# A change to a kernel

A Trainium2 kernel in Tile for eight cores. Each change is traced through the code before it is run; then its result is given, and at the end why.

## The inputs

From the reference program:

~~~python
kernel_name = 'mk_hybrid_d1_jaxref_r8_488964'
~~~

The reference program's inputs, by name, type and shape, before any split over the cores:

~~~text
L0_attn_a_x: bfloat16 [8, 256, 128]
L0_attn_a_Wq: bfloat16 [128, 128]
L0_attn_a_Wk: bfloat16 [128, 128]
L0_attn_a_Wv: bfloat16 [128, 128]
L0_attn_a_Wo: bfloat16 [128, 128]
L0_attn_a_bo: bfloat16 [128]
L0_attn_b_Wqkv: bfloat16 [384, 128]
L0_attn_b_bqkv: bfloat16 [384]
L0_attn_b_Wo: bfloat16 [128, 128]
L0_attn_b_bo: bfloat16 [128]
L0_ffn_router_w: bfloat16 [16, 128]
L0_ffn_bias: bfloat16 [16]
L0_ffn_gate_w: bfloat16 [16, 128, 128]
L0_ffn_up_w: bfloat16 [16, 128, 128]
L0_ffn_down_w: bfloat16 [16, 128, 128]
L0_ffn_sh_gate_w: bfloat16 [128, 256]
L0_ffn_sh_up_w: bfloat16 [128, 256]
L0_ffn_sh_down_w: bfloat16 [256, 128]
~~~

## The kernel

This version passes the check below. Lines that stand in the diff are not repeated here, as marked.

~~~python
import numpy as np
import concourse.bass as bass
import concourse.tile as tile
from concourse import mybir
from concourse.kernels.custom_comms.mesh import tile_mesh_allgather_device
F32 = mybir.dt.float32
BF = mybir.dt.bfloat16
HF = mybir.dt.float16
ALU = mybir.AluOpType
ACT = mybir.ActivationFunctionType
AX = mybir.AxisListType
ET = mybir.EngineType
EXPS = "natural_log_exp_and_others"
SILUS = "silu_and_others"
def input_shard_spec():
    return {"L0_attn_a_x": (("core_a", "core_b", "hbm"), None, None)}
def _consts():
    import ml_dtypes
    p = np.arange(128)
    ident = np.eye(128, dtype=np.float32)
    causal = (np.arange(64)[None, :] >= (p % 64)[:, None]).astype(np.float32)
    blk = np.zeros((128, 16, 9), np.float32)
    blk[p, p // 8, :] = 1.0
    sel = (np.arange(16)[None, :] == (p % 32)[:, None]).astype(np.float32)
    hm = (((p // 8) % 4)[:, None] == np.arange(4)[None, :]).astype(np.float32)
    er = ((p % 32)[:, None] == (8 * ((np.arange(4) + 1) % 4))[None, :]).astype(np.float32)
    bfc = np.concatenate([ident, causal, blk.reshape(128, 144), sel], axis=1).astype(ml_dtypes.bfloat16)
    fc = np.concatenate([hm, hm / np.sqrt(8.0), er], axis=1).astype(np.float32)
    return bfc, fc
def kernel(tc, ins, outs):
    nc = tc.nc
    out = outs[0]
    V, S, G, T = nc.vector, nc.scalar, nc.gpsimd, nc.tensor
    bfc_np, fc_np = _consts()
    bfc_d = nc.inline_tensor(bfc_np, name="bfc")
# ... lines 36 to 53 stand in the diff
        blk = bfc[:, 192:336]
        sel = bfc[:, 336:352]
        fcst = wp.tile([128, 12], F32, name="fcst_s")
        dma(fcst[:], fc_d[:])
# ... lines 58 to 65 stand in the diff
        dma(rb[:], ins["L0_ffn_bias"][:].unsqueeze(0).to_broadcast([128, 16]))
        gw = wp.tile([128, 18, 128], BF, name="gw")
        uw = wp.tile([128, 18, 128], BF, name="uw")
        dw = wp.tile([128, 18, 128], BF, name="dw")
# ... lines 70 to 174 stand in the diff
            qm = ap.tile([128, 4, 256], HF, name="qm")
            S.activation(rk[:], pk[:, 0:256], ACT.Relu, scale=-1.0)
            V.tensor_scalar(mq[:], pq[:, 0:256], 0.0, None, op0=ALU.min)
# ... lines 178 to 252 stand in the diff
                for j in range(4):
                    h = 4 * b + j
# ... lines 255 to 277 stand in the diff
                V.reciprocal(den[:, c, :], den[:, c, :])
                for par in range(2):
                    r = rows_of(par)
# ... lines 281 to 379 stand in the diff
                                stop=(i == 8 and k == 1),
                                skip_group_check=True,
                            )
                gs, c4, smk, sc = R["gs"], R["c4"], R["sm"], R["sc"]
                th = ap.tile([128, 2, 16], F32, name="th" + tag)
                s2 = ap.tile([128, 8, 2, 4], F32, name="s2" + tag)
                prs = ap.tile([128, 8, 6], F32, name="prs" + tag)
                m8 = ap.tile([128, 2, 8], F32, name="m8" + tag)
                e8 = ap.tile([128, 2, 8], F32, name="e8" + tag)
                wv = ap.tile([128, 2, 17], F32, name="wv" + tag)
                ws = ap.tile([128, 2], F32, name="ws" + tag)
                cT = ap.tile([128, 256], HF, name="cT" + tag)
                h_mm(0)
                u_mm(0)
# ... lines 394 to 402 stand in the diff
                    rb2[:].rearrange("p c (g a) -> p (c g) a", a=4).unsqueeze(2).to_broadcast([128, 8, 2, 4]),
                    op=ALU.add,
                )
                s2f = s2[:].rearrange("p g r a -> p g (r a)")
# ... lines 407 to 415 stand in the diff
                    V.scalar_tensor_tensor(
                        smk[:, c, 0:16].rearrange("p (g a) -> p g a", a=4),
                        gs[:, c, 0:4].unsqueeze(2).to_broadcast([128, 4, 4]),
                        m8[:, c, 1:2],
                        s2[:, 4 * c : 4 * c + 4, 0, :],
# ... lines 421 to 434 stand in the diff
                        c4[:, c, :, 0:16],
                        wv[:, c, 0:16].unsqueeze(1).to_broadcast([128, 4, 16]),
                        ws[:, c : c + 1],
                        2.5,
# ... lines 439 to 525 stand in the diff
                T.matmul(pvv[:, c * 128 : c * 128 + 128], xT[:, c * 128 : c * 128 + 128], wbT[:, 256:384], start=True, stop=True)
            kj = ap.tile([128, 4, 256], HF, name="kj")
            qj = ap.tile([128, 4, 256], HF, name="qj")
            q2 = ap.tile([128, 4, 256], HF, name="q2")
            def q_evac(j, eng):
                if eng is V:
                    V.tensor_scalar(qj[:, j, :], pq[:, 0:256], bq32[:, 0:1], hms[:, j : j + 1], op0=ALU.add, op1=ALU.mult)
                else:
                    S.activation(qj[:, j, :], pq[:, 0:256], ACT.Identity, bias=bqh[:, j : j + 1], scale=hms[:, j : j + 1])
            def k_evac(j):
                S.activation(kj[:, j, :], pk[:, 0:256], ACT.Identity, bias=bqh[:, 4 + j : 5 + j], scale=hm[:, j : j + 1])
# ... lines 537 to 577 stand in the diff
            def avb(n):
                j, b = n // 4, n % 4
                h = 4 * b + j
                for c in range(2):
                    for kt in range(2):
                        T.matmul(
                            pav[:, c * 144 + h * 9 : c * 144 + h * 9 + 9],
                            pr[n][:, kt, c * 128 : c * 128 + 128],
                            vb[:, kt, h, :],
                            start=(kt == 0),
# ... lines 588 to 617 stand in the diff
        nc.sync.dma_start(out.rearrange("r (p c) d -> p r (c d)", c=2), every[:])
~~~

## The check

Each version is built for the chip and then run in the instruction-level simulator with its race detector on. The run must end, and the outputs must be finite and agree with the reference within bounds. A version can fail by a data race, a semaphore race, a deadlock, NaN or inf, wrong values, a read of memory that it has not written, or a refusal by the build. The simulator fills memory that was never written with NaN and refuses most reads of bytes that still belong to an earlier tile. Tile gives a tile its slot at its first write; tiles of one tag take their slots in the order in which the code first writes them, while other ready work may be reordered; a deadlock over slots is found when the kernel is built.

## Change 1, to the kernel above

~~~diff
--- before.py
+++ after.py
@@ -36,18 +36,18 @@
     fc_d = nc.inline_tensor(fc_np, name="fcst")
     with tc.sbuf_pool(name="w", bufs=1) as wp, tc.sbuf_pool(name="act", bufs=1) as ap, tc.sbuf_pool(
         name="roll", bufs=4
-    ) as rp, tc.psum_pool(name="ps", bufs=8) as pp:
+    ) as rp, tc.psum_pool(name="ps", bufs=1) as pp:
         every = wp.tile([128, 8, 256], BF, name="every")
-        def bank(name, dt=F32):
-            return pp.tile([128, 512 if dt == F32 else 1024], dt, tag="bank", name=name)
+        res = pp.tile([128, 512], F32, tag="res", name="res")
+        def bank(i, name, dt=F32):
+            return pp.tile([128, 512 if dt == F32 else 1024], dt, tag=f"b{i}", name=name)
         dma = nc.sync.dma_start
         x0 = wp.tile([128, 2, 128], BF, name="x0")
         dma(x0[:], ins["L0_attn_a_x"][0].rearrange("(p c) d -> p c d", c=2))
         wa = wp.tile([128, 4, 128], BF, name="wa")
         bfc = wp.tile([128, 352], BF, name="bfc_s")
-        dma(wa[:, 1, :], ins["L0_attn_a_Wk"][:, :])
         dma(bfc[:], bfc_d[:])
-        for i, k in ((0, "Wq"), (2, "Wv"), (3, "Wo")):
+        for i, k in ((1, "Wk"), (0, "Wq"), (2, "Wv"), (3, "Wo")):
             dma(wa[:, i, :], ins["L0_attn_a_" + k][:, :])
         ident = bfc[:, 0:128]
         causal = bfc[:, 128:192]
@@ -58,8 +58,8 @@
         hm = fcst[:, 0:4]
         hms = fcst[:, 4:8]
         er = fcst[:, 8:12]
-        boa = wp.tile([128, 128], BF, name="boa")
-        dma(boa[:], ins["L0_attn_a_bo"][:].unsqueeze(0).to_broadcast([128, 128]))
+        bo = wp.tile([1, 2, 128], BF, name="bo_s")
+        dma(bo[:, 0, :], ins["L0_attn_a_bo"][:].unsqueeze(0))
         rw = wp.tile([16, 128], BF, name="rw")
         dma(rw[:], ins["L0_ffn_router_w"][:, :])
         rb = wp.tile([128, 16], BF, name="rb")
@@ -70,105 +70,120 @@
         for t, k in ((gw, "sh_gate_w"), (uw, "sh_up_w")):
             dma(t[:, 0:2, :].rearrange("p e f -> p (e f)"), ins["L0_ffn_" + k][:, :])
         dma(dw[:, 0:2, :], ins["L0_ffn_sh_down_w"].rearrange("(e d) f -> d e f", e=2))
-        for hf in range(2):
+        wb = wp.tile([128, 4, 128], BF, name="wb")
+        bqb = wp.tile([128, 4], BF, name="bqb")
+        def experts(hf):
             for t, k in ((gw, "gate_w"), (uw, "up_w"), (dw, "down_w")):
                 dma(t[:, 2 + 8 * hf : 10 + 8 * hf, :], ins["L0_ffn_" + k][8 * hf : 8 * hf + 8].rearrange("e d f -> d e f"))
-        wb = wp.tile([128, 4, 128], BF, name="wb")
+        experts(0)
         wqkv = ins["L0_attn_b_Wqkv"].rearrange("(h c d) i -> c h d i", h=16, c=3, d=8)
         bqkv = ins["L0_attn_b_bqkv"].rearrange("(h c d) -> c h d", h=16, c=3, d=8)
-        bqb = wp.tile([128, 4], BF, name="bqb")
         for c in range(3):
             dma(wb[:, c, :], wqkv[c])
             dma(bqb[:, c : c + 1], bqkv[c].unsqueeze(2))
         dma(wb[:, 3, :], ins["L0_attn_b_Wo"][:, :])
-        bob = wp.tile([128, 128], BF, name="bob")
-        dma(bob[:], ins["L0_attn_b_bo"][:].unsqueeze(0).to_broadcast([128, 128]))
+        experts(1)
+        dma(bo[:, 1, :], ins["L0_attn_b_bo"][:].unsqueeze(0))
         with tc.manual_schedule(engines={ET.PE, ET.Activation, ET.DVE, ET.Pool}):
             S.preload_act_table_set(EXPS)
+            zer = wp.tile([128, 256], HF, name="zer")
+            G.memset(zer[:], 0.0)
             eps = wp.tile([128, 1], F32, name="eps")
             G.memset(eps[:], 1e-5)
-            zer = wp.tile([128, 128], HF, name="zer")
-            G.memset(zer[:], 0.0)
+            one1 = wp.tile([1, 128], BF, name="one1")
+            G.memset(one1[:], 1.0)
             va = wp.tile([128, 2, 16, 9], HF, name="va")
             G.memset(va[:], 1.0)
+            identh = wp.tile([128, 128], HF, name="identh")
             vb = wp.tile([128, 2, 16, 9], HF, name="vb")
-            G.memset(vb[:], 1.0)
             Mj = [wp.tile([128, 2, 128], HF, name=f"M{j}") for j in range(4)]
-            for j in range(4):
-                G.memset(Mj[j][:], 0.0)
             rt = {}
-            for tag in "bd":
-                rt[tag] = dict(
-                    gs=ap.tile([128, 2, 8], F32, name="gs" + tag),
-                    c4=ap.tile([128, 2, 4, 32], HF, name="c4" + tag),
-                    sm=ap.tile([128, 2, 17], F32, name="smk" + tag),
-                    sc=ap.tile([128, 2, 17], F32, name="sc" + tag),
-                )
-                G.memset(rt[tag]["gs"][:], -1e30)
-                G.memset(rt[tag]["c4"][:], 0.0)
-                G.memset(rt[tag]["sm"][:], 1e30)
-                G.memset(rt[tag]["sc"][:], 2e-20)
-            identh = wp.tile([128, 128], HF, name="identh")
-            G.tensor_copy(identh[:], ident)
-            def ln_stats(x, st, mv, c):
-                V.bn_stats(st[:, c, :], x[:, c, :])
-                V.bn_aggr(mv[:, c, :], st[:, c, :])
-            def ln_tiles(tag):
-                return dict(
-                    st=ap.tile([128, 2, 6], F32, name="st" + tag),
-                    mv=ap.tile([128, 2, 2], F32, name="mv" + tag),
-                    rs=ap.tile([128, 2], F32, name="rs" + tag),
-                    xn=ap.tile([128, 2, 128], HF, name="xn" + tag),
-                    xT=ap.tile([128, 256], HF, name="xT" + tag),
-                )
-            def ln_rest(x, L, natural=False):
-                mv, rs, xn, xT = L["mv"], L["rs"], L["xn"], L["xT"]
+            def warm(n, w=256):
+                for _ in range(n):
+                    T.matmul(res[:, 512 - w : 512], zer[:, 0:128], zer[:, 0:w], start=True, stop=True, skip_group_check=True)
+            def late_memsets():
+                G.memset(vb[:], 1.0)
+                for j in range(4):
+                    G.memset(Mj[j][:], 0.0)
+                for tag in "bd":
+                    rt[tag] = dict(
+                        gs=ap.tile([128, 2, 8], F32, name="gs" + tag),
+                        c4=ap.tile([128, 2, 4, 32], HF, name="c4" + tag),
+                        sm=ap.tile([128, 2, 17], F32, name="smk" + tag),
+                        sc=ap.tile([128, 2, 17], F32, name="sc" + tag),
+                    )
+                    G.memset(rt[tag]["gs"][:], -1e30)
+                    G.memset(rt[tag]["c4"][:], 0.0)
+                    G.memset(rt[tag]["sm"][:], 1e30)
+                    G.memset(rt[tag]["sc"][:], 2e-20)
+            def layernorm(x, tag, banks, natural=False, mid=None, post=None, fill=(0, 0, 0)):
+                st = ap.tile([128, 2, 6], F32, name="st" + tag)
+                mv = ap.tile([128, 2, 2], F32, name="mv" + tag)
+                rs = ap.tile([128, 2], F32, name="rs" + tag)
+                xc = ap.tile([128, 2, 128], HF, name="xc" + tag)
+                xn = ap.tile([128, 2, 128], HF, name="xn" + tag)
+                xT = ap.tile([128, 256], HF, name="xT" + tag)
+                for c in range(2):
+                    V.bn_stats(st[:, c, :], x[c])
+                for c in range(2):
+                    V.bn_aggr(mv[:, c, :], st[:, c, :])
                 S.activation(rs[:], mv[:, :, 1], ACT.Ln, bias=eps[:])
                 S.activation(rs[:], rs[:], ACT.Exp, scale=-0.5)
-                pt = [bank("xt0", HF), bank("xt1", HF)]
-                for c in range(2):
-                    V.tensor_scalar(xn[:, c, :], x[:, c, :], mv[:, c, 0:1], rs[:, c : c + 1], op0=ALU.subtract, op1=ALU.mult)
+                if post is not None:
+                    post()
+                for c in range(2):
+                    V.tensor_scalar(xc[:, c, :], x[c], mv[:, c, 0:1], None, op0=ALU.subtract)
+                if mid is not None:
+                    mid()
+                warm(fill[0])
+                pt = [bank(banks[c], f"xt{c}", HF) for c in range(2)]
+                for c in range(2):
+                    V.tensor_scalar(xn[:, c, :], xc[:, c, :], rs[:, c : c + 1], None, op0=ALU.mult)
                     T.transpose(pt[c][:, 0:128], xn[:, c, :], identh[:])
-                dst = [
-                    (xT[:].rearrange("p (t c) -> p c t", c=2)[:, c, :] if natural else xT[:, c * 128 : c * 128 + 128])
-                    for c in range(2)
-                ]
-                V.tensor_copy(dst[0], pt[0][:, 0:128])
-                S.copy(dst[1], pt[1][:, 0:128])
+                    warm(fill[1 + c])
+                for c in range(2):
+                    dst = xT[:].rearrange("p (t c) -> p c t", c=2)[:, c, :] if natural else xT[:, c * 128 : c * 128 + 128]
+                    V.tensor_copy(dst, pt[c][:, 0:128])
                 return xT
-            La = ln_tiles("a")
-            for c in range(2):
-                V.bn_stats(La["st"][:, c, :], x0[:, c, :])
-            for c in range(2):
-                V.bn_aggr(La["mv"][:, c, :], La["st"][:, c, :])
+            resc = [res[:, 0:128], res[:, 128:256]]
             waT = wp.tile([128, 512], BF, name="waT")
-            pw = [bank(f"pw{i}", BF) for i in range(2)]
-            for n, i in enumerate((1, 0, 2)):
-                T.transpose(pw[n // 2][:, (n % 2) * 128 : (n % 2) * 128 + 128], wa[:, i, :], ident)
-            xT = ln_rest(x0, La, natural=True)
-            V.tensor_copy(waT[:, 128:256], pw[0][:, 0:128])
-            V.tensor_copy(waT[:, 0:128], pw[0][:, 128:256])
-            S.copy(waT[:, 256:384], pw[1][:, 0:128])
-            pk, pq = bank("pk"), bank("pq")
+            warm(8)
+            pw = bank(1, "pw", BF)
+            def wa_t(i):
+                T.transpose(pw[:, i * 128 : i * 128 + 128], wa[:, i, :], ident)
+            def a_mid():
+                G.tensor_copy(identh[:], ident)
+                wa_t(1)
+                wa_t(0)
+                wa_t(2)
+                T.matmul(res[:, 0:256], ident, x0[:].rearrange("p c d -> p (c d)"), start=True, stop=False, skip_group_check=True)
+                S.copy(waT[:, 128:256], pw[:, 128:256])
+            xT = layernorm([x0[:, 0, :], x0[:, 1, :]], "a", (2, 3), natural=True, mid=a_mid, fill=(2, 1, 1))
+            S.copy(waT[:, 0:128], pw[:, 0:128])
+            S.copy(waT[:, 256:384], pw[:, 256:384])
+            pk, pq, pvv = bank(4, "pk"), bank(5, "pq"), bank(6, "pv")
             T.matmul(pk[:, 0:256], waT[:, 128:256], xT[:], start=True, stop=True)
             T.matmul(pq[:, 0:256], waT[:, 0:128], xT[:], start=True, stop=True)
-            pkv = bank("pkv")
-            for c in range(2):
-                T.matmul(pkv[:, c * 256 : c * 256 + 256], xT[:, c * 128 : c * 128 + 128], waT[:, 128:384], start=True, stop=True)
-            pwo = bank("pwo", BF)
-            T.transpose(pwo[:, 0:128], wa[:, 3, :], ident)
-            xb = ap.tile([128, 2, 128], F32, name="xb1")
-            G.tensor_tensor(xb[:], x0[:], boa[:].unsqueeze(1).to_broadcast([128, 2, 128]), op=ALU.add)
+            for c in range(2):
+                T.matmul(pvv[:, c * 128 : c * 128 + 128], xT[:, c * 128 : c * 128 + 128], waT[:, 256:384], start=True, stop=True)
+            wa_t(3)
+            T.matmul(
+                res[:, 0:256].rearrange("p (c d) -> p c d", c=2),
+                one1[:],
+                bo[:, 0:1, :].to_broadcast([1, 2, 128]),
+                start=False,
+                stop=False,
+                skip_group_check=True,
+            )
+            warm(2)
+            late_memsets()
             rb2 = wp.tile([128, 2, 16], F32, name="rb2")
             for c in range(2):
                 G.tensor_scalar(rb2[:, c, :], rb[:], 2.0, 3.0, op0=ALU.mult, op1=ALU.add)
-            pkv3 = pkv[:].rearrange("p (c f) -> p c f", c=2)
             rk = ap.tile([128, 256], HF, name="rk")
             ek = ap.tile([128, 256], HF, name="ek")
             mq = ap.tile([128, 256], HF, name="mq")
             eq = ap.tile([128, 256], HF, name="eq")
-            rkt = ap.tile([128, 2, 128], HF, name="rkt")
-            ekt = ap.tile([128, 2, 128], HF, name="ekt")
             kT = ap.tile([128, 256], HF, name="kTa")
             qT = ap.tile([128, 256], HF, name="qTa")
             ktok = ap.tile([128, 2, 128], HF, name="ktok")
@@ -178,75 +193,66 @@
             S.activation(ek[:], rk[:], ACT.Exp, scale=-1.0)
             S.activation(eq[:], mq[:], ACT.Exp)
             V.scalar_tensor_tensor(kT[:], pk[:, 0:256], 0.0, ek[:], op0=ALU.max, op1=ALU.add)
+            pkt = bank(7, "pkt", HF)
+            for c in range(2):
+                T.transpose(pkt[:, c * 128 : c * 128 + 128], kT[:, c * 128 : c * 128 + 128], identh[:])
             V.scalar_tensor_tensor(qT[:], pq[:, 0:256], 0.0, eq[:], op0=ALU.max, op1=ALU.add)
-            S.activation(rkt[:], pkv3[:, :, 0:128], ACT.Relu, scale=-1.0)
-            S.activation(ekt[:], rkt[:], ACT.Exp, scale=-1.0)
-            S.copy(va[:, :, :, 0:8], pkv3[:, :, 128:256].rearrange("p c (h d) -> p c h d", d=8))
+            S.copy(va[:, :, :, 0:8], pvv[:, 0:256].rearrange("p (c h d) -> p c h d", c=2, d=8))
+            S.copy(waT[:, 384:512], pw[:, 384:512])
+            S.copy(ktok[:].rearrange("p c d -> p (c d)"), pkt[:, 0:256])
             for j in range(4):
-                V.tensor_scalar(qm[:, j, :], qT[:], hm[:, j : j + 1], None, op0=ALU.mult)
-            V.scalar_tensor_tensor(ktok[:], pkv3[:, :, 0:128], 0.0, ekt[:], op0=ALU.max, op1=ALU.add)
-            sbanks = [bank(f"sb{b}") for b in range(4)]
+                if j < 3:
+                    V.tensor_scalar(qm[:, j, :], qT[:], hm[:, j : j + 1], None, op0=ALU.mult)
+                else:
+                    S.activation(qm[:, j, :], qT[:], ACT.Copy, scale=hm[:, j : j + 1])
+            warm(3)
+            pst = bank(7, "pst")
+            va2 = va[:].rearrange("p c h e -> p c (h e)")
+            T.matmul(pst[:, 0:144], ktok[0:64, 0, :], va2[0:64, 0, :], start=True, stop=True)
+            T.matmul(pst[:, 144:288], ktok[:, 0, :], va2[:, 0, :], start=True, stop=True)
+            T.matmul(pst[:, 288:432], ktok[:, 0, :], va2[:, 0, :], start=True, stop=False)
+            T.matmul(pst[:, 288:432], ktok[0:64, 1, :], va2[0:64, 1, :], start=False, stop=True)
+            sbanks = [bank(1 + b, f"sb{b}") for b in range(4)]
             sm = [ap.tile([128, 8, 64], HF, name=f"sm{b}") for b in range(4)]
-            for j in range(4):
-                for c in range(2):
+            for c in range(2):
+                for j in range(4):
                     for par in range(2):
                         t0 = c * 128 + par * 64
-                        for b in (3, 0, 1, 2):
+                        for b in (3, 0, 2, 1):
                             T.matmul(
-                                sbanks[b][64 * par : 64 * par + 64, (j * 2 + c) * 64 : (j * 2 + c) * 64 + 64],
+                                sbanks[b][64 * par : 64 * par + 64, (c * 4 + j) * 64 : (c * 4 + j) * 64 + 64],
                                 kT[32 * b : 32 * b + 32, t0 : t0 + 64],
                                 qm[32 * b : 32 * b + 32, j, t0 : t0 + 64],
                                 start=True,
                                 stop=True,
                             )
-            pst = bank("pst")
-            va2 = va[:].rearrange("p c h e -> p c (h e)")
-            T.matmul(pst[:, 0:144], ktok[0:64, 0, :], va2[0:64, 0, :], start=True, stop=True)
-            T.matmul(pst[:, 144:288], ktok[:, 0, :], va2[:, 0, :], start=True, stop=True)
-            T.matmul(pst[:, 288:432], ktok[:, 0, :], va2[:, 0, :], start=True, stop=False)
-            T.matmul(pst[:, 288:432], ktok[0:64, 1, :], va2[0:64, 1, :], start=False, stop=True)
             stt = ap.tile([128, 3, 144], HF, name="stt")
-            sraw = ap.tile([128, 3, 144], HF, name="sraw")
-            smr = ap.tile([128, 8, 64], HF, name="smr")
-            cm8 = causal.unsqueeze(1).to_broadcast([128, 8, 64])
-            S.copy(smr[:], sbanks[3][:].rearrange("p (c e) -> p c e", c=8))
-            G.tensor_tensor(sm[3][:], smr[:], cm8, op=ALU.mult)
-            S.copy(sraw[:], pst[:, 0:432].rearrange("p (c e) -> p c e", c=3))
-            G.tensor_tensor(stt[:], sraw[:], blk.unsqueeze(1).to_broadcast([128, 3, 144]), op=ALU.mult)
-            S.copy(waT[:, 384:512], pwo[:, 0:128])
-            for b in range(3):
-                V.tensor_tensor(sm[b][:], sbanks[b][:].rearrange("p (c e) -> p c e", c=8), cm8, op=ALU.mult)
-            pav = [bank("pav0"), bank("pav1")]
+            smr = ap.tile([128, 4, 8, 64], HF, name="smr")
+            cm4 = causal.unsqueeze(1).to_broadcast([128, 4, 64])
+            def sbv(b, c):
+                return sbanks[b][:, c * 256 : c * 256 + 256].rearrange("p (j e) -> p j e", j=4)
+            def sbcopy(b, c):
+                S.copy(smr[:, b, 4 * c : 4 * c + 4, :], sbv(b, c))
+            def mask(eng, b, c, raw):
+                src = smr[:, b, 4 * c : 4 * c + 4, :] if raw else sbv(b, c)
+                eng.tensor_tensor(sm[b][:, 4 * c : 4 * c + 4, :], src, cm4, op=ALU.mult)
+            def state(lo, hi):
+                V.tensor_tensor(
+                    stt[:, lo:hi, :],
+                    pst[:, lo * 144 : hi * 144].rearrange("p (c e) -> p c e", c=hi - lo),
+                    blk.unsqueeze(1).to_broadcast([128, hi - lo, 144]),
+                    op=ALU.mult,
+                )
+            pav = [bank(5, "pav0"), bank(6, "pav1")]
             def rows_of(par):
                 return slice(64 * par, 64 * par + 64)
-            def av(b, c):
-                for j in range(4):
-                    h = 4 * b + j
-                    for par in range(2):
-                        T.matmul(
-                            pav[par][rows_of(par), c * 144 + h * 9 : c * 144 + h * 9 + 9],
-                            sm[b][rows_of(par), j * 2 + c, :],
-                            va[rows_of(par), c, h, :],
-                            start=True,
-                            stop=(c * 2 + par == 0),
-                            skip_group_check=True,
-                        )
-                        if c * 2 + par > 0:
-                            T.matmul(
-                                pav[par][rows_of(par), c * 144 + h * 9 : c * 144 + h * 9 + 9],
-                                qT[:, c * 128 + par * 64 : c * 128 + par * 64 + 64],
-                                stt[:, c * 2 + par - 1, h * 9 : h * 9 + 9],
-                                start=False,
-                                stop=True,
-                                skip_group_check=True,
-                            ) if False else None
             def inter(c, par):
                 T.matmul(
                     pav[par][rows_of(par), c * 144 : c * 144 + 144],
                     qT[:, c * 128 + par * 64 : c * 128 + par * 64 + 64],
                     stt[:, c * 2 + par - 1, :],
-                    start=True,
-                    stop=False,
+                    start=False,
+                    stop=True,
                     skip_group_check=True,
                 )
             def av_heads(b, c):
@@ -255,23 +261,38 @@
                     for par in range(2):
                         T.matmul(
                             pav[par][rows_of(par), c * 144 + h * 9 : c * 144 + h * 9 + 9],
-                            sm[b][rows_of(par), j * 2 + c, :],
+                            sm[b][rows_of(par), c * 4 + j, :],
                             va[rows_of(par), c, h, :],
-                            start=(c * 2 + par == 0),
+                            start=True,
                             stop=True,
                             skip_group_check=True,
                         )
-            inter(0, 1)
-            for b in range(4):
-                av_heads(b, 0)
-            inter(1, 0)
-            inter(1, 1)
-            for b in range(4):
-                av_heads(b, 1)
+            for c in range(2):
+                sbcopy(3, c)
+                sbcopy(2, c)
+                sbcopy(1, c)
+                mask(V, 0, c, False)
+                mask(G, 3, c, True)
+                mask(V, 2, c, True)
+                mask(V, 1, c, True)
+                if c == 0:
+                    state(0, 1)
+                else:
+                    state(1, 3)
             den = ap.tile([128, 2, 16], F32, name="den")
             oa = ap.tile([128, 2, 16, 8], HF, name="oa")
+            oT = ap.tile([128, 256], HF, name="oTa")
             pv = [pav[i][:, 0:288].rearrange("p (c h e) -> p c h e", c=2, h=16) for i in range(2)]
-            for c in range(2):
+            ot = []
+            for c in range(2):
+                for b in (0, 2, 1, 3):
+                    av_heads(b, c)
+                    warm(1)
+                if c == 0:
+                    inter(0, 1)
+                else:
+                    inter(1, 0)
+                    inter(1, 1)
                 for par in range(2):
                     r = rows_of(par)
                     V.tensor_scalar(den[r, c, :], pv[par][r, c, :, 8], 1e-5, None, op0=ALU.add)
@@ -281,99 +302,80 @@
                     V.tensor_tensor(
                         oa[r, c], pv[par][r, c, :, 0:8], den[r, c, :].unsqueeze(2).to_broadcast([64, 16, 8]), op=ALU.mult
                     )
-            def out_proj(o, woT, bias, xb, tag, natural):
-                L = ln_tiles("p" + tag)
-                oT = ap.tile([128, 256], HF, name="oT" + tag)
-                o2 = o[:].rearrange("p c h d -> p c (h d)")
-                x1 = ap.tile([128, 2, 128], F32, name="x1" + tag)
-                pt = [bank("ot0", HF), bank("ot1", HF)]
-                for c in range(2):
-                    T.transpose(pt[c][:, 0:128], o2[:, c, :], identh[:])
-                if bias is None:
-                    V.tensor_copy(oT[:, 0:128], pt[0][:, 0:128])
-                    S.copy(oT[:, 128:256], pt[1][:, 0:128])
-                else:
-                    V.tensor_scalar(oT[:, 0:128], pt[0][:, 0:128], bias, None, op0=ALU.add)
-                    S.activation(oT[:, 128:256], pt[1][:, 0:128], ACT.Identity, bias=bias)
-                py = [bank("py0"), bank("py1")]
-                oTc = oT[:].rearrange("p (t c) -> p c t", c=2) if natural else oT[:].rearrange("p (c t) -> p c t", c=2)
-                for c in range(2):
-                    T.matmul(py[c][:, 0:128], oTc[:, c, :], woT, start=True, stop=True)
-                for c in range(2):
-                    V.tensor_tensor(x1[:, c, :], py[c][:, 0:128], xb[:, c, :], op=ALU.add)
-                    V.bn_stats(L["st"][:, c, :], x1[:, c, :])
-                for c in range(2):
-                    V.bn_aggr(L["mv"][:, c, :], L["st"][:, c, :])
-                return x1, L
-            x1, Lb = out_proj(oa, waT[:, 384:512], None, xb, "a", True)
+            warm(4)
+            for c in range(2):
+                ot.append(bank(1 + c, f"ot{c}", HF))
+                T.transpose(ot[c][:, 0:128], oa[:, c].rearrange("p h d -> p (h d)"), identh[:])
+                V.tensor_copy(oT[:, c * 128 : c * 128 + 128], ot[c][:, 0:128])
+                warm(1)
+            oTc = oT[:].rearrange("p (t c) -> p c t", c=2)
+            for c in range(2):
+                T.matmul(resc[c], oTc[:, c, :], waT[:, 384:512], start=False, stop=True, skip_group_check=True)
             wbT = wp.tile([128, 512], BF, name="wbT")
             rwT = wp.tile([128, 16], BF, name="rwT")
             bq32 = wp.tile([128, 4], F32, name="bq32")
             bqh = wp.tile([128, 8], F32, name="bqh")
-            def prep_router():
-                prw = bank("prw", BF)
-                T.transpose(prw[:, 0:16], rw[:], ident[0:16, 0:16])
-                S.copy(rwT[:], prw[:, 0:16])
+            prw = bank(3, "prw", BF)
+            T.transpose(prw[:, 0:16], rw[:], ident[0:16, 0:16])
+            S.copy(rwT[:], prw[:, 0:16])
+            G.tensor_copy(bq32[:, 0:3], bqb[:, 0:3])
+            for j in range(4):
+                G.tensor_tensor(bqh[:, j : j + 1], bq32[:, 0:1], hms[:, j : j + 1], op=ALU.mult)
+                G.tensor_tensor(bqh[:, 4 + j : 5 + j], bq32[:, 1:2], hm[:, j : j + 1], op=ALU.mult)
+                G.tensor_tensor(bqh[:, 4 + j : 5 + j], bqh[:, 4 + j : 5 + j], er[:, j : j + 1], op=ALU.add)
             def prep_b():
-                G.tensor_copy(bq32[:, 0:3], bqb[:, 0:3])
-                for j in range(4):
-                    G.tensor_tensor(bqh[:, j : j + 1], bq32[:, 0:1], hms[:, j : j + 1], op=ALU.mult)
-                    G.tensor_tensor(bqh[:, 4 + j : 5 + j], bq32[:, 1:2], hm[:, j : j + 1], op=ALU.mult)
-                    G.tensor_tensor(bqh[:, 4 + j : 5 + j], bqh[:, 4 + j : 5 + j], er[:, j : j + 1], op=ALU.add)
-                pt = bank("wtb", BF)
+                pt = bank(4, "wtb", BF)
                 for i in range(4):
                     T.transpose(pt[:, i * 128 : i * 128 + 128], wb[:, i, :], ident)
                 S.copy(wbT[:], pt[:, 0:512])
-            prep_router()
-            def moe(x, L, tag, out_dt, mid):
+            def moe(tag, mid, fill):
                 R = rt[tag]
-                xT = ln_rest(x, L)
-                S.preload_act_table_set(SILUS)
-                pl = bank("pl")
+                xT = layernorm(resc, "m" + tag, (6, 7), mid=mid, post=lambda: S.preload_act_table_set(SILUS), fill=fill)
+                pl = bank(5, "pl")
                 for c in range(2):
                     T.matmul(pl[:, c * 16 : c * 16 + 16], xT[:, c * 128 : c * 128 + 128], rwT[:], start=True, stop=True)
-                py = bank("pyy")
-                T.matmul(py[:, 0:256], zer[:], xT[:], start=True, stop=False, skip_group_check=True)
                 ph, pu, aa, gg, gc = {}, {}, {}, {}, {}
                 def h_mm(i):
-                    ph[i] = bank("ph")
+                    ph[i] = bank(1 + i % 2, "ph")
                     for k in range(2):
                         T.matmul(ph[i][:, k * 256 : k * 256 + 256], gw[:, 2 * i + k, :], xT[:], start=True, stop=True)
                 def u_mm(i):
-                    pu[i] = bank("pu")
+                    pu[i] = bank(3 + i % 3, "pu")
                     for k in range(2):
                         T.matmul(pu[i][:, k * 256 : k * 256 + 256], uw[:, 2 * i + k, :], xT[:], start=True, stop=True)
                 def silu(i):
-                    aa[i] = rp.tile([128, 512], HF, name="a_silu")
+                    aa[i] = rp.tile([128, 512], HF, name="a_silu", bufs=9)
                     S.activation(aa[i][:], ph[i][:], ACT.Silu)
                 def tt(i):
                     gg[i] = rp.tile([128, 512], HF, name="g_act", bufs=9)
                     V.tensor_tensor(gg[i][:], aa[i][:], pu[i][:], op=ALU.mult)
                 pcb, cb = {}, {}
-                def cb_mm(i):
-                    b = (i - 1) % 4
-                    pcb[i] = bank("pcb")
+                def cb_mm(i0):
+                    for i in (i0, i0 + 1):
+                        pcb[i] = bank(6 + (i - 1) % 2, "pcb")
                     for k in range(2):
-                        e = 2 * i + k - 2
-                        T.matmul(
-                            pcb[i][:, k * 256 : k * 256 + 256],
-                            sel[32 * b : 32 * b + 32, e : e + 1].to_broadcast([32, 128]),
-                            cT[32 * b : 32 * b + 32, :],
-                            start=True,
-                            stop=True,
-                        )
+                        for i in (i0, i0 + 1):
+                            b = (2 * k + i - i0) % 4
+                            e = 2 * i + k - 2
+                            T.matmul(
+                                pcb[i][:, k * 256 : k * 256 + 256],
+                                sel[32 * b : 32 * b + 32, e : e + 1].to_broadcast([32, 128]),
+                                cT[32 * b : 32 * b + 32, :],
+                                start=True,
+                                stop=True,
+                            )
                 def cb_copy(i):
-                    cb[i] = rp.tile([128, 512], HF, name="cb", bufs=6)
+                    cb[i] = rp.tile([128, 512], HF, name="cb", bufs=8)
                     S.copy(cb[i][:], pcb[i][:])
                 def g2(i, eng):
-                    gc[i] = rp.tile([128, 512], HF, name="g2", bufs=6)
+                    gc[i] = rp.tile([128, 512], HF, name="g2", bufs=8)
                     eng.tensor_tensor(gc[i][:], gg[i][:], cb[i][:], op=ALU.mult)
                 def down(i):
                     g = gg[i] if i == 0 else gc[i]
                     for k in range(2):
                         for c in range(2):
                             T.matmul(
-                                py[:, c * 128 : c * 128 + 128],
+                                resc[c],
                                 g[:, k * 256 + c * 128 : k * 256 + c * 128 + 128],
                                 dw[:, 2 * i + k, :],
                                 start=False,
@@ -394,9 +396,13 @@
                 h_mm(1)
                 u_mm(1)
                 S.activation(th[:], pl[:, 0:32].rearrange("p (c e) -> p c e", c=2), ACT.Tanh, scale=0.5)
-                silu(0)
                 S.activation(sc[:, :, 0:16], th[:], ACT.Identity, bias=1.0)
-                silu(1)
+                for i in range(6):
+                    silu(i)
+                    if i + 2 < 8:
+                        h_mm(i + 2)
+                    if i == 0:
+                        u_mm(2)
                 V.tensor_tensor(
                     s2[:],
                     th[:].rearrange("p c (g a) -> p (c g) a", a=4).unsqueeze(2).to_broadcast([128, 8, 2, 4]),
@@ -407,9 +413,6 @@
                 V.tensor_tensor(prs[:, :, 0:4], s2f[:, :, 0:4], s2f[:, :, 1:5], op=ALU.add)
                 V.tensor_tensor(prs[:, :, 4:6], s2f[:, :, 0:2], s2f[:, :, 2:4], op=ALU.add)
                 V.tensor_reduce(gs[:, :, 0:4], prs[:].rearrange("p (c g) s -> p c g s", c=2), axis=AX.X, op=ALU.max)
-                h_mm(2)
-                u_mm(2)
-                silu(2)
                 for c in range(2):
                     V.max(m8[:, c, :], gs[:, c, :])
                 for c in range(2):
@@ -421,14 +424,12 @@
                         op0=ALU.is_ge,
                         op1=ALU.mult,
                     )
-                tt(0)
                 for c in range(2):
                     V.max(e8[:, c, :], smk[:, c, 0:16])
                 for c in range(2):
                     V.scalar_tensor_tensor(
                         wv[:, c, :], smk[:, c, :], e8[:, c, 3:4], sc[:, c, :], op0=ALU.is_ge, op1=ALU.mult, accum_out=ws[:, c : c + 1]
                     )
-                tt(1)
                 V.reciprocal(ws[:], ws[:])
                 for c in range(2):
                     V.tensor_scalar(
@@ -439,87 +440,71 @@
                         op0=ALU.mult,
                         op1=ALU.mult,
                     )
-                h_mm(3)
-                silu(3)
-                down(0)
-                u_mm(3)
-                pc = bank("pc", HF)
+                pc = bank(6, "pc", HF)
                 for c in range(2):
                     T.transpose(pc[:, c * 128 : c * 128 + 128], c4[:, c, :, :].rearrange("p b e -> p (b e)"), identh[:])
                 S.copy(cT[:], pc[:, 0:256])
+                tt(0)
+                u_mm(3)
+                cb_mm(1)
+                silu(6)
+                h_mm(8)
+                tt(1)
+                cb_copy(1)
+                cb_copy(2)
+                u_mm(4)
+                down(0)
                 tt(2)
-                h_mm(4)
-                silu(4)
-                cb_mm(1)
-                cb_mm(2)
-                u_mm(4)
-                cb_copy(1)
+                u_mm(5)
+                cb_mm(3)
+                silu(7)
+                g2(1, G)
                 tt(3)
-                cb_copy(2)
-                g2(1, G)
-                h_mm(5)
-                silu(5)
-                u_mm(5)
-                tt(4)
                 g2(2, V)
-                cb_mm(3)
+                u_mm(6)
                 cb_copy(3)
-                h_mm(6)
-                silu(6)
+                cb_copy(4)
                 down(1)
                 down(2)
-                u_mm(6)
+                tt(4)
+                u_mm(7)
+                cb_mm(5)
+                silu(8)
+                g2(3, G)
                 tt(5)
-                g2(3, G)
-                cb_mm(4)
-                cb_copy(4)
-                h_mm(7)
-                silu(7)
-                u_mm(7)
-                tt(6)
-                g2(4, V)
-                cb_mm(5)
+                u_mm(8)
                 cb_copy(5)
-                h_mm(8)
-                silu(8)
-                S.preload_act_table_set(EXPS)
-                u_mm(8)
-                down(3)
-                down(4)
-                g2(5, G)
-                tt(7)
-                cb_mm(6)
                 cb_copy(6)
                 cb_mm(7)
+                g2(4, G)
+                tt(6)
                 cb_copy(7)
+                cb_copy(8)
+                if tag == "b":
+                    S.preload_act_table_set(EXPS)
+                down(3)
+                g2(5, V)
+                tt(7)
+                g2(6, G)
                 tt(8)
-                g2(6, V)
-                cb_mm(8)
-                cb_copy(8)
+                down(4)
                 down(5)
-                down(6)
                 g2(7, V)
                 down(7)
                 g2(8, V)
+                down(6)
                 down(8)
-                if mid is not None:
-                    mid()
-                x2 = ap.tile([128, 2, 128], out_dt, name="x2" + tag)
-                if out_dt == BF:
-                    V.tensor_tensor(x2[:], py[:, 0:256].rearrange("p (c d) -> p c d", c=2), x[:], op=ALU.add)
-                    return x2, None
-                L2 = ln_tiles("q" + tag)
-                for c in range(2):
-                    V.tensor_tensor(x2[:, c, :], py[:, c * 128 : c * 128 + 128], x[:, c, :], op=ALU.add)
-                    V.bn_stats(L2["st"][:, c, :], x2[:, c, :])
-                for c in range(2):
-                    V.bn_aggr(L2["mv"][:, c, :], L2["st"][:, c, :])
-                return x2, L2
-            x2, Lc = moe(x1, Lb, "b", F32, prep_b)
-            xb2 = ap.tile([128, 2, 128], F32, name="xb2")
-            G.tensor_tensor(xb2[:], x2[:], bob[:].unsqueeze(1).to_broadcast([128, 2, 128]), op=ALU.add)
-            xT = ln_rest(x2, Lc)
-            pk, pq, pvv = bank("pkb"), bank("pqb"), bank("pvv")
+            moe("b", prep_b, (4, 0, 0))
+            xT = layernorm(resc, "c", (2, 3), fill=(4, 0, 0))
+            T.matmul(
+                res[:, 0:256].rearrange("p (c d) -> p c d", c=2),
+                one1[:],
+                bo[:, 1:2, :].to_broadcast([1, 2, 128]),
+                start=False,
+                stop=False,
+                skip_group_check=True,
+            )
+            pk, pq, pvv = bank(6, "pkb"), bank(7, "pqb"), bank(1, "pvv")
             T.matmul(pq[:, 0:256], wbT[:, 0:128], xT[:], start=True, stop=True)
             T.matmul(pk[:, 0:256], wbT[:, 128:256], xT[:], start=True, stop=True)
             for c in range(2):
@@ -537,41 +522,39 @@
             q_evac(0, V)
             k_evac(0)
             S.copy(vb[:, :, :, 0:8], pvv[:, 0:256].rearrange("p (c h d) -> p c h d", c=2, d=8))
-            k_evac(1)
-            q_evac(1, S)
-            k_evac(2)
-            q_evac(2, S)
-            k_evac(3)
-            q_evac(3, S)
-            pav = bank("pavb")
+            for j in range(1, 4):
+                k_evac(j)
+                q_evac(j, S)
+            pav = bank(1, "pavb")
             p1, p2, pr = {}, {}, {}
-            def p1_mm(n):
+            pm = res[:, 256:384].bitcast(HF)
+            def p1_mm(n, c):
                 j, b = n // 4, n % 4
                 rows = slice(32 * b, 32 * b + 32)
-                p1[n] = bank("p1")
-                for c in range(2):
-                    T.matmul(
-                        p1[n][:, c * 256 : c * 256 + 256], qj[rows, j, c * 128 : c * 128 + 128], kj[rows, j, :], start=True, stop=True
-                    )
+                if c == 0:
+                    p1[n] = bank(2 + n % 4, "p1")
+                T.matmul(
+                    p1[n][:, c * 256 : c * 256 + 256], qj[rows, j, c * 128 : c * 128 + 128], kj[rows, j, :], start=True, stop=True
+                )
             def rmax(n):
                 j, b = n // 4, n % 4
                 col = 32 * b + 8 * ((j + 1) % 4)
                 V.tensor_reduce(
                     Mj[j][:, :, col], p1[n][:].rearrange("p (c k) -> p c k", c=2), axis=AX.X, op=ALU.max, negate=True
                 )
-            def m_fold(j):
-                pm = bank("pm", HF)
+            def m_tr(j):
                 for c in range(2):
                     T.transpose(pm[:, c * 128 : c * 128 + 128], Mj[j][:, c, :], identh[:])
-                V.tensor_tensor(q2[:, j, :], qj[:, j, :], pm[:, 0:256], op=ALU.add)
-            def p2_mm(n):
+            def m_add(j, r=slice(0, 128)):
+                V.tensor_tensor(q2[r, j, :], qj[r, j, :], pm[r, 0:256], op=ALU.add)
+            def p2_mm(n, kt):
                 j, b = n // 4, n % 4
                 rows = slice(32 * b, 32 * b + 32)
-                p2[n] = bank("p2")
-                for kt in range(2):
-                    T.matmul(
-                        p2[n][:, kt * 256 : kt * 256 + 256], kj[rows, j, kt * 128 : kt * 128 + 128], q2[rows, j, :], start=True, stop=True
-                    )
+                if kt == 0:
+                    p2[n] = bank(6 + n % 2, "p2")
+                T.matmul(
+                    p2[n][:, kt * 256 : kt * 256 + 256], kj[rows, j, kt * 128 : kt * 128 + 128], q2[rows, j, :], start=True, stop=True
+                )
             def ex(n):
                 pr[n] = rp.tile([128, 2, 256], HF, name="pr")
                 S.activation(pr[n][:], p2[n][:].rearrange("p (k q) -> p k q", k=2), ACT.Exp)
@@ -588,30 +571,72 @@
                             stop=(kt == 1),
                             skip_group_check=True,
                         )
-            for n in range(3):
-                p1_mm(n)
-            for n in range(23):
-                if n < 16:
-                    rmax(n)
-                    if n + 3 < 16:
-                        p1_mm(n + 3)
-                if 5 <= n and n - 5 < 16:
-                    p2_mm(n - 5)
+            def pairs(seq):
+                for half in range(2):
+                    for f, n in seq:
+                        f(n, half)
+            rden = ap.tile([128, 2, 4, 4], F32, name="rden")
+            ob = ap.tile([128, 2, 4, 4, 8], HF, name="ob")
+            pv = pav[:, 0:288].rearrange("p (c b j e) -> p c b j e", c=2, b=4, j=4)
+            def norm(lo, hi):
+                for c in range(2):
+                    V.reciprocal(rden[:, c, :, lo:hi], pv[:, c, :, lo:hi, 8])
+                for c in range(2):
+                    V.tensor_tensor(
+                        ob[:, c, :, lo:hi, :],
+                        pv[:, c, :, lo:hi, 0:8],
+                        rden[:, c, :, lo:hi].unsqueeze(3).to_broadcast([128, 4, hi - lo, 8]),
+                        op=ALU.mult,
+                    )
+            pairs([(p1_mm, 0), (p1_mm, 1)])
+            pairs([(p1_mm, 2), (p1_mm, 3)])
+            for n in range(16):
+                rmax(n)
+                if n % 4 == 0 and n > 0:
+                    m_add(n // 4 - 1)
+                if n == 14:
+                    m_add(3, slice(0, 64))
+                if n % 4 == 3:
+                    m_tr(n // 4)
+                if n == 13:
+                    m_tr(3)
+                seq = []
+                if n + 4 < 16:
+                    seq.append((p1_mm, n + 4))
+                if n >= 5:
+                    seq.append((p2_mm, n - 5))
+                pairs(seq)
+                if n >= 5:
                     ex(n - 5)
-                if 7 <= n and n - 7 < 16:
+                if n >= 7:
                     avb(n - 7)
-                if n < 17 and n % 4 == 0 and n > 0:
-                    m_fold(n // 4 - 1)
-            pv = pav[:, 0:288].rearrange("p (c h e) -> p c h e", c=2, h=16)
-            rden = ap.tile([128, 2, 16], F32, name="rden")
-            ob = ap.tile([128, 2, 16, 8], HF, name="ob")
-            V.reciprocal(rden[:], pv[:, :, :, 8])
-            for c in range(2):
-                V.tensor_tensor(
-                    ob[:, c], pv[:, c, :, 0:8], rden[:, c, :].unsqueeze(2).to_broadcast([128, 16, 8]), op=ALU.mult
-                )
-            x3, Ld = out_proj(ob, wbT[:, 384:512], bq32[:, 2:3], xb2, "b", False)
-            mine, _ = moe(x3, Ld, "d", BF, None)
+            m_add(3, slice(64, 128))
+            pairs([(p2_mm, 11), (p2_mm, 12)])
+            ex(11)
+            ex(12)
+            avb(9)
+            avb(10)
+            p2_mm(13, 0)
+            p2_mm(13, 1)
+            ex(13)
+            avb(11)
+            norm(0, 3)
+            pairs([(p2_mm, 14), (p2_mm, 15)])
+            ex(14)
+            ex(15)
+            for n in range(12, 16):
+                avb(n)
+            norm(3, 4)
+            oT = ap.tile([128, 256], HF, name="oTb")
+            ot = [bank(2 + c, f"otb{c}", HF) for c in range(2)]
+            for c in range(2):
+                T.transpose(ot[c][:, 0:128], ob[:, c].rearrange("p b j d -> p (b j d)"), identh[:])
+                V.tensor_scalar(oT[:, c * 128 : c * 128 + 128], ot[c][:, 0:128], bq32[:, 2:3], None, op0=ALU.add)
+                T.matmul(resc[c], oT[:, c * 128 : c * 128 + 128], wbT[:, 384:512], start=False, stop=True, skip_group_check=True)
+            moe("d", None, (4, 0, 0))
+            mine = ap.tile([128, 2, 128], BF, name="mine")
+            V.tensor_copy(mine[:, 0, :], resc[0])
+            S.copy(mine[:, 1, :], resc[1])
         tile_mesh_allgather_device(
             tc, every[:], mine[:].rearrange("p c d -> p (c d)"), "R p f -> S p R f", replica_groups=[list(range(8))]
         )
~~~

### Trace

1. The hunks, in diff order.
   - PSUM pool: 8 rotating "bank" slots become `bufs=1` with tags `res` and `b1`..`b7`.
   - Bias: `boa`/`bob` become `bo` [1,2,128]. Expert loads are split by `experts(hf)`.
   - Setup and layernorm: new `zer` [128,256], `one1`, `warm`, `late_memsets` and `layernorm` with `xc`. x0 goes into `res[:, 0:256]` by an identity matmul.
   - Attention a: `pkt` transposes give `ktok`. Score columns become `c*4+j`. Head products now come before `inter`.
   - Output projections go into `resc` with `start=False`.
   - MoE: bank indices, roll depths and `cb_mm` row groups change. `down` goes into `resc`.
   - Attention b: `pm` is a view of `res[:, 256:384]`, with paired matmuls and a split `norm`. `mine` is copied from `resc`.

2. PSUM space. `res` plus b1..b7 is 8 tags, each 512 fp32 or 1024 half elements, 2 KiB. That is 8 banks of 2 KiB, exactly the 16 KiB of a partition. It fits.

3. Does a reused bank deadlock under manual order? In attention a, `pw` (b1) is last read by `S.copy(waT[:, 384:512], ...)`, emitted before sb0 takes b1. `pkt` (b7) is read by `S.copy(ktok...)`, which `pst` needs anyway.
   - In MoE, pu[0..2] take b3, b4, b5. b5 held `pl`, whose reader Tanh is emitted before `u_mm(2)`. `u_mm(3)` needs b3, freed by `tt(0)`, emitted just before it. `h_mm(8)` needs b1, freed by `silu(6)`, also before it.
   - `cb_mm(3)` needs b6 and b7, freed by `cb_copy(1)` and `cb_copy(2)`. `cb_mm(7)` needs the copies of 5 and 6, both emitted earlier.
   - In attention b, `p1_mm(n+4)` reuses the bank of p1[n] after `rmax(n)`. `p2_mm(n)` needs `ex(n-2)`. `ex(14)` needs the `pr` slot of 10, and `avb(10)` is emitted earlier.
   No cycle appears.

4. New names and first writers. `identh` is written by `G.tensor_copy` inside `a_mid`, before the first transpose of `xn`. `vb`, `Mj` and `rt` are filled by `late_memsets` before use. `one1` has a memset and `bo` has two DMAs. `mine` gets both halves from V and S. Each read has a writer.

5. The split fold: at n=13 `m_tr(3)` transposes `Mj[3]` when only its n=12 and n=13 are reduced. Their columns lie below 64, so `pm` rows 0..63 are complete, and `m_add(3, slice(0, 64))` reads just those at n=14. At n=15 the transpose is repeated, and rows 64..127 are added later. Values are complete at each read.

6. Row groups in `cb_mm(1)`: k=0 uses b=0 for i=1 (bank 6) and b=1 for i=2 (bank 7). k=1 uses b=2 (bank 6) and b=3 (bank 7). Thus rows 0..31 and rows 64..95 both write b6, with one matmul for another bank between them. The old `cb_mm` kept one row group per bank. The Trainium skill's PSUM page says different row tiles may not access one bank at the same time, and queue order alone is not enough. Whether the two overlap here depends on timing. This stays a possible bank conflict.

7. What do the accumulate flags do in `res`? `a_mid` writes x0: `T.matmul(res[:, 0:256], ident, x0..., start=True, stop=False, ...)`. The bits of columns 0..255 are set in all four quadrants.
   - `layernorm` then calls `warm(fill[0])` with 2. Each trip is `T.matmul(res[:, 512 - w : 512], zer[:, 0:128], zer[:, 0:w], start=True, ...)` with w=256, writing columns 256..511 on 128 partitions.
   - The columns are disjoint from x0, so is x0 safe? Its data is, its bits are not. The Trainium skill's PSUM page states that a first matmul clears the written bits of the whole 2 KiB bank in every quadrant it writes, leaving the data.
   - `res` is [128,512] fp32, exactly one bank, so after the first warm trip the bits of columns 0..255 are clear.

8. The next write to those columns is the bias: `T.matmul(res[:, 0:256]..., one1[:], bo[:, 0:1, :]..., start=False, ...)`. With clear bits it overwrites. x0 is replaced by the bias row, and nothing reloads x0.

9. Middle trip. After the bias come `warm(2)`, `warm(3)`, the `warm(1)` calls and `warm(4)`. The bits are clear again, so `T.matmul(resc[c], oTc[:, c, :], ..., start=False, ...)` overwrites the bias. `resc` then holds only the projection.
   - In `moe("b", prep_b, (4, 0, 0))` the layernorm reads `resc`, then `warm(4)` clears the bits. `down(0)` with k=0 overwrites. The remaining downs find set bits and add, because no warm runs between them. The residual is lost again.

10. Last trip. The b bias follows `warm(4)` and overwrites the MoE sum. `m_tr` transposes half data into `res`, and the skill says such a transpose clears the bank's bits as a first matmul does. The b projection then overwrites the bias. After `moe("d", None, (4, 0, 0))`, `mine` holds only the last MoE output, without its residual.

11. The same rule in attention a. `av_heads` now uses `start=True` for each of 16 heads in one pav bank, then `inter` adds with `start=False` over 144 columns. Each head's start clears the bits of earlier heads on those quadrants. When `inter(0, 1)` runs on rows 64..127, only the last head's 9 columns (head 15, order 0,2,1,3) still have bits. The other 135 columns are overwritten by the inter-chunk term, numerator and denominator alike. The old order put `inter` first with one start and the heads adding, which was sound.

12. Is the result non-finite? Overwrites land finite products over written memory. The denominators that remain are sums of positive features plus 1e-5, and layernorm has eps. Finite values are expected.

13. Weighing. The lost residual in steps 8 to 10 and the lost head products in step 11 follow from TensorE program order on every schedule. The row-group sharing in step 6 is only possible. The forecast is a finished run with finite outputs far from the reference, since the residual path is missing.

Verdict before the run: it gives wrong values (chance of passing: 21 in 100).

### Result

The version failed with a data race.

~~~text
concourse.bass_interp.WorkerRaceCondition: Worker process crashed during simulation: 1 (exit code 1), 2 (exit code 1), 3 (exit code 1), 4 (exit code 1), 5 (exit code 1), 6 (exit code 1), 7 (exit code 1), 8 (exit code 1)
Worker 1 raised bass_rust.PsumBankConflict: PSUM bank conflict (core 0): PE WRITE(pcb_604) and the earlier PE WRITE(pcb_604) both use PSUM bank 6, partitions 0-31, and nothing orders them: the earlier instruction is PE instruction #448 and engine PE is only synchronized with PE instructions through #442. PSUM collision: two Tensor Engine matmuls from different row tiles (stationary operands at SBUF partitions 0 and 64, tiling mode 32x128) write the same PSUM bank quadrant (partitions 0-127 and 0-127) without ordering. The PE array runs different row tiles of one tiling mode concurrently; on tr [cut]
Prior Instruction I-606 :  PE Matmult wait:S[Activation_88]>=31 out=[dt.float32@pcb_604_set:[[512, 128], [1, 256]]] in=[dt.float16@cTb_532_set:[[256, 32], [1, 256]], dt.bfloat16@bfc_s_111_set+336:[[352, 32], [0, 128]]] start_tensor_calc=True stop_tensor_calc=True tile_size=(32, 128) tile_position=(0, 0) ldweights=False  layer=timed_kernel
Current Instruction I-608 :  PE Matmult out=[dt.float32@pcb_604_set+256:[[512, 128], [1, 256]]] in=[dt.float16@cTb_532_set+16384:[[256, 32], [1, 256]], dt.bfloat16@bfc_s_111_set+22865:[[352, 32], [0, 128]]] start_tensor_calc=True stop_tensor_calc=True tile_size=(32, 128) tile_position=(64, 0) ldweights=False  update:S[PE_88]+=3 layer=timed_kernel
Prior Instruction Traceback:
File "kernel.py", line 497, in kernel
moe("b", prep_b, (4, 0, 0))
File "kernel.py", line 449, in moe
cb_mm(1)
File "kernel.py", line 360, in cb_mm
T.matmul(
~~~

## Trying a fix

Step 6 found it: for pcb_604, I-606 and I-608 are the k=0 and k=1 matmuls of i=1, from rows 0 and 64, both into bank 6. The message is cut after "on tr". The written-bit faults of steps 7 to 11 lie behind it and are mended too.

~~~diff
--- before.py
+++ after.py
@@ -99,7 +99,7 @@
             Mj = [wp.tile([128, 2, 128], HF, name=f"M{j}") for j in range(4)]
             rt = {}
-            def warm(n, w=256):
+            def warm(n, w=256, first=False):
                 for _ in range(n):
-                    T.matmul(res[:, 512 - w : 512], zer[:, 0:128], zer[:, 0:w], start=True, stop=True, skip_group_check=True)
+                    T.matmul(res[:, 512 - w : 512], zer[:, 0:128], zer[:, 0:w], start=first, stop=True, skip_group_check=True)
             def late_memsets():
                 G.memset(vb[:], 1.0)
@@ -148,5 +148,5 @@
             resc = [res[:, 0:128], res[:, 128:256]]
             waT = wp.tile([128, 512], BF, name="waT")
-            warm(8)
+            warm(8, first=True)
             pw = bank(1, "pw", BF)
             def wa_t(i):
@@ -252,6 +252,6 @@
                     qT[:, c * 128 + par * 64 : c * 128 + par * 64 + 64],
                     stt[:, c * 2 + par - 1, :],
-                    start=False,
-                    stop=True,
+                    start=True,
+                    stop=False,
                     skip_group_check=True,
                 )
@@ -264,5 +264,5 @@
                             sm[b][rows_of(par), c * 4 + j, :],
                             va[rows_of(par), c, h, :],
-                            start=True,
+                            start=(c * 2 + par == 0),
                             stop=True,
                             skip_group_check=True,
@@ -286,7 +286,4 @@
             ot = []
             for c in range(2):
-                for b in (0, 2, 1, 3):
-                    av_heads(b, c)
-                    warm(1)
                 if c == 0:
                     inter(0, 1)
@@ -294,4 +291,7 @@
                     inter(1, 0)
                     inter(1, 1)
+                for b in (0, 2, 1, 3):
+                    av_heads(b, c)
+                    warm(1)
                 for par in range(2):
                     r = rows_of(par)
@@ -356,5 +356,5 @@
                     for k in range(2):
                         for i in (i0, i0 + 1):
-                            b = (2 * k + i - i0) % 4
+                            b = i - i0
                             e = 2 * i + k - 2
                             T.matmul(
@@ -528,5 +528,5 @@
             pav = bank(1, "pavb")
             p1, p2, pr = {}, {}, {}
-            pm = res[:, 256:384].bitcast(HF)
+            pm = pav[:, 288:416].bitcast(HF)
             def p1_mm(n, c):
                 j, b = n // 4, n % 4
~~~

Bank 6 now takes only rows 0 to 31 and bank 7 only rows 32 to 63 in `cb_mm`. After x0, no start and no half transpose touches `res`; `inter` starts its columns before the heads add. `pm` ends at column 416 of 512 in the bank of `pav`, and each `avb` pair finishes between transposes. The main risks are a later ordering fault never reached before and the mixed half and fp32 use of that bank. Chance of passing: 77 in 100.

The patched version passed the check.

The run confirms that the patched version ends without a conflict and with outputs within bounds; it was not run on a chip. The `cb_mm` line cures the reported fault. No run tested the flag, order and `pm` hunks alone. Given up are the four alternating row groups, the head products before `inter`, and the place of `pm` in `res`, apart from the bank of `pav`, so `avb` and `m_add` now share one bank. Rows 64 to 127 of `cT` are still filled but no longer read.

## Why change 1 failed

The rule that decides the case comes from the message and the PSUM page: two row tiles of one tiling mode may not write one bank quadrant without ordering. A matmul of the same tiling mode for another bank between them orders nothing by itself.

Before the change the row group did not depend on k, so both halves of a `pcb` tile came from one row tile. The repair's `b = i - i0` restores that, and bank 6 passes to i=3 only after `cb_copy(1)` has read it.

A chip would be harmed: the PSUM page measures such writes as `PSUM_COLLISION`, error 1004 at four or more fp32 columns, and these write 256.

The trace in hindsight. Step 6 found the pair, bank 6 and the rule, then went wrong with "Whether the two overlap here depends on timing. This stays a possible bank conflict." It assumed the check needs an overlap in time. The check counts accesses that nothing orders, and the step had itself cited that queue order is not enough. The two matmuls write one tile, where Tile gives two TensorE instructions queue order only, and no other engine's access to it stands between them in the printed loop, so the report was certain.

Step 13 repeated the error by ranking it below wrong values. The race stops the run inside the first MoE, before any output is compared.

Steps 7 to 11 describe separate faults by the PSUM page's flag rule; no run shows their values. The patched version has them removed: later `warm` calls use `start=first` with False, `inter` opens its columns with a start before the heads add, and `pm` moves from `res` to `pav`. There the transposes clear no open group, since `avb` issues the two matmuls of each head and chunk `c` back to back.

To carry over. When a change picks the stationary row group per matmul, list the start partition of every matmul into each PSUM bank quadrant: two different row tiles of one tiling mode with no ordering between them are a reported conflict, even on one queue with another bank's matmul between.
